# A change to a kernel

A Trainium2 kernel in raw Bass. Each change is traced through the code before it is run; then its result is given, and at the end why.

## The inputs

The reference program's inputs, by name, type and shape:

~~~text
x: float32 [8, 128, 256]
ctx_2048: float32 [8, 128, 256]
mask_Bx1x2048_fk1: float32 [8, 1, 256]
L0_attn_Wq: float32 [256, 2048]
L0_attn_Wk: float32 [256, 2048]
L0_attn_Wv: float32 [256, 4096]
L0_attn_Wo: float32 [4096, 256]
L0_attn_Wa: float32 [256, 16]
L0_attn_Wb: float32 [256, 16]
L0_attn_qcw: float32 [2048, 4]
L0_attn_qcb: float32 [2048]
L0_attn_kcw: float32 [2048, 4]
L0_attn_kcb: float32 [2048]
L0_attn_vcw: float32 [4096, 4]
L0_attn_vcb: float32 [4096]
L0_xattn_Wq: float32 [128, 128]
L0_xattn_bq: float32 [128]
L0_xattn_Wk: float32 [128, 128]
L0_xattn_bk: float32 [128]
L0_xattn_Wv: float32 [128, 128]
L0_xattn_bv: float32 [128]
L0_ffn_router_w: float32 [8, 256]
L0_ffn_shared_gate: float32 [176, 256]
L0_ffn_shared_up: float32 [176, 256]
L0_ffn_shared_down: float32 [256, 176]
L0_ffn_w_gate: float32 [8, 176, 256]
L0_ffn_w_up: float32 [8, 176, 256]
L0_ffn_w_down: float32 [8, 256, 176]
~~~

## The kernel

This version passes the check below. Parts that the changes do not touch are left out, as marked.

~~~python
from contextlib import ExitStack
import numpy as np
import concourse.bass as bass
from concourse import mybir
F32, F16, BF16 = mybir.dt.float32, mybir.dt.float16, mybir.dt.bfloat16
ACT = mybir.ActivationFunctionType
ALU = mybir.AluOpType
AX = mybir.AxisListType
P = 128
B, T, H = 8, 128, 256
CH = H // P
HK, DK, VE = 16, 128, 256
TAPS = 4
TILES = 2 + VE // P
G = 2
NB = B // G
TOK = NB * T
STEPS = HK * G
LOOPS = STEPS // 4 - 2
LEVELS = 7
XH, XD = 16, 8
NE, NI, NIH = 8, 176, 88
# ... lines 23 to 26 left out
UNITS = B * 8
LAG = 6
# ... lines 29 to 67 left out
def need(eng, sem, value):
    if isinstance(value, int) and value <= 0:
        return
    eng.wait_ge(sem, value)
# ... lines 72 to 79 left out
def build(nc, d, out):
    with ExitStack() as whole:
        def sem(name):
            return whole.enter_context(nc.semaphore(name))
        def sb(name, shape, dt, ctx=whole):
            return ctx.enter_context(nc.sbuf_tensor(name, shape, dt))
        psum = whole.enter_context(nc.psum_tensor("psum", [P, 8, 512], F32))
        bank = [psum[:, n, :] for n in range(4)]
        quad = psum[:, 4:8, :]
# ... lines 89 to 93 left out
        mv = sb("mv", [P, B, 2], F32)
        lnv = sb("lnv", [P, B], F32)
        rstd = sb("rstd", [P, B], F32)
        epsc = sb("epsc", [P, 1], F32)
        stackcol = sb("stackcol", [P, 4], F32)
        maskrow = sb("maskrow", [P, B, H], F32)
        maskcol = sb("maskcol", [P, B, 2], F32)
        wqs = sb("wqs", [P, 4, P], F32)
        wks = sb("wks", [P, 4, P], F32)
        wvt = sb("wvt", [P, P], F32)
        bvrow = sb("bvrow", [P, P], F32)
        bias5 = sb("bias5", [5, 2, 4, P], F16)
        mask5 = sb("mask5", [5, B, H], F16)
        kst = sb("kst", [P, B, 4, H], F16)
        vv = sb("vv", [P, B, 2, P], F32)
# ... lines 109 to 146 left out
        decay = lb("decay", [P, NB, 2, T], F32)
        lm = lb("lm", [P, 4, NB, 2, T], F32)
        ct = lb("ct", [P, 4, LEVELS, NB, T], F16)
        ux = lb("ux", [P, 2, NB, 2, T], F16)
        t1b = lb("t1b", [P, NB, T], F16)
        t1c = lb("t1c", [P, NB, T], F16)
        x0h = lb("x0h", [P, NB, T], F16)
        x0f = lb("x0f", [P, NB, T], F32)
        r16 = lb("r16", [P, NB, T], F16)
# ... lines 156 to 166 stand in the diff
            return sb(name, shape, dt, late)
        wgb = fb("wgb", [P, CH, NE, NI], BF16)
        wub = fb("wub", [P, CH, NE, NI], BF16)
        wdb = fb("wdb", [NIH, NE, 2, H], BF16)
        xm = fb("xm", [P, B, H], F32)
        qh = fb("qh", [P, 2, 2 * H], F16)
        qst = fb("qst", [P, 4, 2, H], F16)
        mx = fb("mx", [P, 2, 2, 4, 2], F32)
        mxs = fb("mxs", [P, 2, 2, 4, 2], F32)
        mrow = fb("mrow", [P, 2, 2, 2, 4, 32], F16)
        et = fb("et", [P, 4, 4, 2, H], F32)
        vz = fb("vz", [P, 2, 2, 4, 160], F32)
        oz = fb("oz", [P, 160], F32)
        lden = fb("lden", [P, H], F32)
# ... lines 181 to 186 stand in the diff
        sut = fb("sut", [P, CH, NI], F32)
        sdt = fb("sdt", [NIH, 2, H], F32)
        rwt = fb("rwt", [P, CH, NE], F32)
        iota8 = fb("iota8", [P, NE], F32)
        logit = fb("logit", [P, B, NE], F32)
        expl = fb("expl", [P, B, NE], F32)
        nmax = fb("nmax", [P, B], F32)
        esum = fb("esum", [P, B], F32)
        ersum = fb("ersum", [P, B], F32)
        top = fb("top", [P, B, 8], F32)
        topi = fb("topi", [P, B, 8], mybir.dt.uint32)
        topf = fb("topf", [P, B, 8], F32)
        hot = fb("hot", [P, 2, B, NE], F32)
# ... lines 200 to 208 left out
        x_loaded, consts_loaded, xattn_loaded, experts_loaded, ffn_loaded, stored = [sem(n) for n in names]
        consts_cast, eps_set, tables_loaded = sem("consts_cast"), sem("eps_set"), sem("tables_loaded")
        stats_done, aggr_done, lnvar_done, rstd_done, xn_done = [sem(n) for n in ("stats_done", "aggr_done", "lnvar_done", "rstd_done", "xn_done")]
        xt_psum, xt_high, xt_low, xt_full = [sem(n) for n in ("xt_psum", "xt_high", "xt_low", "xt_full")]
        gate_psum, gate_step, gate_act, cum_psum, gates_done = [sem(n) for n in ("gate_psum", "gate_step", "gate_act", "cum_psum", "gates_done")]
        conv_scaled, conv_set = sem("conv_scaled"), sem("conv_set")
        w_loaded, w_split, w_high = sem("w_loaded"), sem("w_split"), sem("w_high")
        wo_loaded = [sem("wo_loaded0"), sem("wo_loaded1")]
        proj, biased, tapped, silu = [sem(n) for n in ("proj", "biased", "tapped", "silu")]
        squared, norm_psum, norm_sb, norm_ln, rc_done, part_step, rows_psum, rows_sb = [sem(n) for n in (
            "squared", "norm_psum", "norm_sb", "norm_ln", "rc_done", "part_step", "rows_psum", "rows_sb")]
        exponent, decayed, kq_psum, lm_done, masked = [sem(n) for n in ("exponent", "decayed", "kq_psum", "lm_done", "masked")]
        t1b_psum, t1b_sb, uxb_psum, uxb_sb = [sem(n) for n in ("t1b_psum", "t1b_sb", "uxb_psum", "uxb_sb")]
        t1c_psum, t1c_sb, uxc_psum, uxc_sb = [sem(n) for n in ("t1c_psum", "t1c_sb", "uxc_psum", "uxc_sb")]
        x0_full, res_psum, res_sb, y0_psum, y0_sb, y_psum, y_sb, out_psum, added = [sem(n) for n in (
# ... lines 224 to 235 stand in the diff
             "eg_sig", "eg_h", "sd_psum", "de_psum", "acc_step")]
        ubank = [bank[0], bank[1]]
        ebank = [bank[2], bank[3]]
        bt, bx, ctk, cx = [quad[:, n, :] for n in range(4)]
        ybank = [cx, bt]
        rowsp = ebank[0].bitcast(BF16)[:, 0:P]
        normp = ebank[1][:, 0:2 * NB]
        pairs = [psum[:, 2 * n:2 * n + 2, :] for n in range(3)]
        avb, misc = psum[:, 6, :], psum[:, 7, :]
        order = []
        for n in range(UNITS + LAG):
            if n < UNITS:
# ... lines 248 to 258 left out
        def _(sp):
# ... lines 260 to 264 left out
            sp.dma_start(wab[:, :, 0:HK], d["L0_attn_Wa"].rearrange("(c p) n -> p c n", p=P)).then_inc(consts_loaded, 16)
            sp.dma_start(wab[:, :, HK:], d["L0_attn_Wb"].rearrange("(c p) n -> p c n", p=P)).then_inc(consts_loaded, 16)
            sp.dma_start(cw[:], d["conv_w"]).then_inc(consts_loaded, 16)
            sp.dma_start(cb[:], d["conv_b"]).then_inc(consts_loaded, 16)
            def load_w(h):
                hs_ = bass.ds(h * DK, DK)
                sp.dma_start(wraw[:, 0], d["L0_attn_Wk"].rearrange("(c p) n -> p c n", p=P)[:, :, hs_]).then_inc(w_loaded, 16)
                sp.dma_start(wraw[:, 1], d["L0_attn_Wq"].rearrange("(c p) n -> p c n", p=P)[:, :, hs_]).then_inc(w_loaded, 16)
                for v in range(2):
                    sp.dma_start(wraw[:, 2 + v], d["L0_attn_Wv"].rearrange("(c p) n -> p c n", p=P)[:, :, bass.ds(h * VE + v * P, P)]).then_inc(w_loaded, 16)
            def load_wo(h, ring):
                sp.dma_start(wo[:, ring], d["L0_attn_Wo"].rearrange("(v p) n -> p v n", p=P)[:, bass.ds(h * 2, 2), :]).then_inc(wo_loaded[ring], 16)
            def slot(k):
                a = k.at(2)
                if k.c % 2 == 0:
                    if k.i is None and k.c == -2:
# ... lines 281 to 283 left out
                    if nxt.valid():
                        need(sp, w_split, nxt.head)
                        load_w(nxt.head)
                        if nxt.c // 2 >= 2:
# ... lines 288 to 293 stand in the diff
            for dst, name in ((sgt, "shared_gate_t"), (sut, "shared_up_t"), (rwt, "router_t")):
                sp.dma_start(dst[:], d[name].rearrange("(c p) n -> p c n", p=P)).then_inc(ffn_loaded, 16)
            sp.dma_start(sdt[:], d["shared_down_t"].rearrange("(c p) n -> p c n", p=NIH)).then_inc(ffn_loaded, 16)
            sp.dma_start(iota8[:], d["iota8"]).then_inc(ffn_loaded, 16)
            for b in range(B):
                sp.wait_ge(result, b + 1)
                sp.dma_start(out_v[:, b, :], x1[:, b, :]).then_inc(stored, 16)
            sp.wait_ge(stored, 16 * B)
        @block.gpsimd
        def _(pool):
# ... lines 304 to 310 left out
            g.memset(epsc[:], EPS).then_inc(eps_set, 1)
            pool.wait_ge(consts_loaded, 16 * 7)
            g.tensor_copy(ident16[:], ident[:]).then_inc(consts_cast, 1)
# ... lines 314 to 321 stand in the diff
                if user is not None:
                    pool.wait_ge(proj, user.count(4, 8))
# ... lines 324 to 327 left out
                g.tensor_tensor(w, w, c64[:].to_broadcast([P, TILES * CH * P]), ALU.mult).then_inc(w_high, 1)
                pool.wait_ge(w_high, h * 2 + 1)
                g.tensor_tensor(wh, w, zero[:].to_broadcast([P, TILES * CH * P]), ALU.add).then_inc(w_high, 1)
                g.tensor_copy(cwh[:, ring, :, 0:TAPS], cw[:, h]).then_inc(conv_set, 1)
                g.tensor_copy(cwh[:, ring, :, TAPS], cb[:, h]).then_inc(conv_set, 1)
                pool.wait_ge(w_high, h * 2 + 2)
# ... lines 334 to 342 stand in the diff
                    if not st.valid():
                        return
                    pool.wait_ge(lm_done, st.count(2, 2))
                    need(pool, t1c_psum, st.at(-4).count(6, 6))
# ... lines 347 to 353 stand in the diff
                    g.tensor_tensor(parts[:, 0:12], rc[:], zero[:].to_broadcast([P, 12]), ALU.add).then_inc(part_step, 1)
                    pool.wait_ge(part_step, b0.count(4, 1))
                    g.tensor_tensor(rest[:], rc[:], parts[:, 0:12], ALU.subtract).then_inc(part_step, 1)
                    pool.wait_ge(part_step, b0.count(4, 2))
                    g.tensor_tensor(parts[:, 12:24], rest[:], zero[:].to_broadcast([P, 12]), ALU.add).then_inc(part_step, 1)
                    pool.wait_ge(part_step, b0.count(4, 3))
                    g.tensor_tensor(parts[:, 24:36], rest[:], parts[:, 12:24], ALU.subtract).then_inc(part_step, 1)
                if k.c % 2 == 0 and k.at(4).valid():
                    nxt = k.at(4)
# ... lines 363 to 368 stand in the diff
            pool.wait_ge(y_psum, STEPS * 2)
            pool.wait_ge(z_sb, STEPS * 2)
            pool.wait_ge(uxc_psum, STEPS * 6)
            pool.wait_ge(lm_done, STEPS * 2)
            pool.wait_ge(rows_psum, STEPS)
            pool.wait_ge(exponent, STEPS * 2)
# ... lines 375 to 388 stand in the diff
            def widen(b):
                pool.wait_ge(v_ready, 2 * b + 2)
                need(pool, o_psum, 4 * (b - 1))
                for st in range(2):
                    g.tensor_copy(vz[:, b % 2, st].rearrange("p r (g c) -> p r g c", c=40)[:, :, :, 0:XD],
                                  vv[:, b, st].rearrange("p (r g c) -> p r g c", r=4, c=XD)).then_inc(v_wide, 1)
            def split_max(h):
# ... lines 396 to 398 left out
                mr = mrow[:, h % 2].rearrange("p a g r n -> p (g r) a n")
                g.tensor_scalar(ms, m, -1.0 / WSCALE, None, ALU.mult).then_inc(max_scaled, 1)
# ... lines 401 to 403 left out
                g.tensor_tensor(mr[:, :, :, 25], ms, mr[:, :, :, 24], ALU.subtract).then_inc(max_split, 1)
            def weigh(b):
# ... lines 406 to 418 stand in the diff
                if h % 2 == 0:
                    if h // 2 + 2 < B:
# ... lines 421 to 423 left out
                    if h // 2 + 1 < B:
                        widen(h // 2 + 1)
# ... lines 426 to 442 stand in the diff
                act.wait_ge(xt_full, b + 1)
                s.activation(xth[:, :, b * T:(b + 1) * T], xt[:, :, b * T:(b + 1) * T], ACT.Copy).then_inc(xt_high, 1)
# ... lines 445 to 447 left out
            s.activation(ga[:], ga[:], ACT.Exp, scale=-1.0).then_inc(gate_act, 1)
            act.wait_ge(gate_act, 2)
            s.activation(ga[:], ga[:], ACT.Ln, bias=1.0).then_inc(gate_act, 1)
            def t1_copy(psum_sem, sb_sem, dst, src, st, upto):
                act.wait_ge(psum_sem, st.count(6, upto))
                s.activation(dst, src, ACT.Copy).then_inc(sb_sem, 1)
            def slot(k):
# ... lines 455 to 466 left out
                def bias(n):
                    if a.valid():
# ... lines 469 to 472 left out
                        s.activation(y[:, n], ubank[n % 2].rearrange("p (j t) -> p j t", j=NB), ACT.Identity,
                                     scale=cwh[:, (a.c // 2) % 2, n, TAPS - 1:TAPS],
                                     bias=cwh[:, (a.c // 2) % 2, n, TAPS:TAPS + 1]).then_inc(biased, 1)
# ... lines 476 to 490 left out
                def ycopy(hf):
                    if c.valid():
                        act.wait_ge(y_psum, c.count(2, hf + 1))
                        s.activation(pt[:, 2 * hf:2 * hf + 2], ybank[hf][:, 0:256].rearrange("p (j t) -> p j t", j=2), ACT.Copy).then_inc(y_sb, 1)
                def logs():
                    if b0.valid():
                        act.wait_ge(norm_sb, b0.count(1, 1))
                        s.activation(lnn[:], n2m[:], ACT.Ln).then_inc(norm_ln, 1)
                def rowcopy():
                    if b0.valid():
                        act.wait_ge(rows_psum, b0.count(1, 1))
                        s.activation(rows[:], rowsp, ACT.Copy).then_inc(rows_sb, 1)
                def kq_silu():
# ... lines 504 to 508 left out
                    s.activation(kq[:, r].rearrange("p j a t -> p a j t"), y[:, 0:2], ACT.Silu).then_inc(silu, 1)
                    act.wait_ge(silu, a.count(2, 1))
                    need(act, norm_psum, a.count(1, 0))
                    s.activation(sq[:], kq[:, r], ACT.Square).then_inc(squared, 1)
                def v_silu():
                    if not a.valid():
                        return
                    act.wait_ge(tapped, a.count(12, 12))
# ... lines 517 to 534 stand in the diff
                ccopy(5, 0)
                bcopy(2, 0)
                rowcopy()
                bias(1)
# ... lines 539 to 544 left out
                bias(2)
# ... lines 546 to 554 left out
                bias(3)
                k_split(3)
                ycopy(1)
# ... lines 558 to 564 stand in the diff
                s.activation(qh[:, h % 2], misc, ACT.Copy).then_inc(q_high, 1)
            def weights(n):
                gq, rp = n // 2, n % 2
                act.wait_ge(e_psum, n + 1)
                need(act, o_psum, gq - 3)
                s.activation(et[:, gq % 4, 2 * rp:2 * rp + 2].rearrange("p r a t -> p (r a t)"), pair_of("exp", n).rearrange("p r n -> p (r n)"),
                             ACT.Exp, scale=XD ** -0.5).then_inc(e_done, 1)
            def inverse(b):
                act.wait_ge(o_psum, 4 * b + 4)
                need(act, den_exp, b)
                s.activation(lden[:], avb[:, H:2 * H], ACT.Ln).then_inc(den_ln, 1)
# ... lines 576 to 594 stand in the diff
                s.activation(ft[:, :, cols], bank[b % 2][:, 0:H].rearrange("p (c t) -> p c t", c=CH), ACT.Copy).then_inc(ft_sb, 1)
                act.wait_ge(ft_sb, b + 1)
                s.activation(ftb[:, :, cols], ft[:, :, cols], ACT.Copy).then_inc(ftb_sb, 1)
            act.wait_ge(lg_max, 2)
            s.activation(expl[:], logit[:], ACT.Exp).then_inc(lg_exp, 1)
            for gr in range(G):
                for ih in range(2):
# ... lines 602 to 604 left out
                    s.activation(sigf[:, ih], quad[0:NIH, 0, :], ACT.Sigmoid).then_inc(sh_sig, 1)
                for n_ in range(NE * 2):
                    n = gr * NE * 2 + n_
# ... lines 608 to 633 stand in the diff
                v.tensor_tensor(xtl[:, :, cols], xt[:, :, cols], xth[:, :, cols], ALU.subtract).then_inc(xt_low, 1)
            dve.wait_ge(gate_psum, 1)
            v.tensor_copy(gz[:], bank[2][:, 0:B * 2 * HK]).then_inc(gate_step, 1)
# ... lines 637 to 640 left out
            v.tensor_copy(gcum[:].rearrange("p h b -> p b h"), bank[3][:, 0:B * HK].rearrange("p (b h) -> p b h", b=B)).then_inc(gates_done, 1)
            dve.wait_ge(gates_done, 1)
# ... lines 643 to 649 stand in the diff
                v.tensor_copy(biash, biasf).then_inc(bias_cast, 1)
                dve.wait_ge(mask_cast, 2)
                m5 = mask5[0:4].rearrange("p b n -> p (b n)")
                v.scalar_tensor_tensor(out=m5, in0=m5, scalar=stackcol[0:4, 3:4], in1=maskrow[0:4].rearrange("p b n -> p (b n)"), op0=ALU.mult, op1=ALU.add).then_inc(mask_ready, 1)
                dve.wait_ge(bias_cast, 1)
                v.tensor_copy(bias5[:], biash).then_inc(bias_cast, 1)
                dve.wait_ge(bias_cast, 2)
                v.scalar_tensor_tensor(out=bias5[0:4].rearrange("p k g n -> p (k g n)"), in0=biash[0:4].rearrange("p k g n -> p (k g n)"),
                                       scalar=stackcol[0:4, 2:3], in1=biasf[0:4].rearrange("p k g n -> p (k g n)"), op0=ALU.mult, op1=ALU.add).then_inc(bias_ready, 1)
            def slot(k):
# ... lines 660 to 707 left out
                def lmul(hf):
                    if b0.valid():
# ... lines 710 to 714 left out
                        v.tensor_tensor(lm[:, b0.c % 4, js].rearrange("p j a t -> p (j a t)"), ebank[hf], decay[:, js].rearrange("p j a t -> p (j a t)"), ALU.mult).then_inc(lm_done, 1)
                def add_out(hf):
                    if c.valid():
                        dve.wait_ge(out_psum, c.count(2, hf + 1))
                        bs = slice(4 * c.group + 2 * hf, 4 * c.group + 2 * hf + 2)
                        need(dve, added, c.at(-1).count(2, hf + 1))
                        v.tensor_tensor(x1[:, bs], x1[:, bs], ctk.rearrange("p (j n) -> p j n", j=2), ALU.add).then_inc(added, 1)
# ... lines 722 to 726 left out
                def terms():
# ... lines 728 to 731 left out
                    bs = slice(4 * b0.group, 4 * b0.group + 4)
                    v.scalar_tensor_tensor(out=rc[:, 0:8].rearrange("p (a j) -> p a j", a=2), in0=lnn[:], scalar=-0.5,
# ... lines 734 to 751 stand in the diff
                level_b(0, 1)
                level_b(1, 0)
# ... lines 754 to 765 stand in the diff
                level_c(6, 0)
                taps(2)
# ... lines 768 to 775 left out
                level_b(3, 1)
                taps(3)
# ... lines 778 to 784 stand in the diff
                v.tensor_tensor(q, q, misc.bitcast(F16)[:, 0:2 * H], ALU.add).then_inc(q_full, 1)
            def q_stack_(h):
                dve.wait_ge(q_high, h + 1)
                need(dve, e_psum, 4 * (h - 3))
                v.scalar_tensor_tensor(out=qst[:, h % 4].rearrange("p g n -> p (g n)"), in0=qh[:, h % 2], scalar=stackcol[:, 0:1], in1=misc,
                                       op0=ALU.mult, op1=ALU.add).then_inc(q_stack, 1)
            def maxima(n):
                h, g2, rp = n // 4, n // 2 % 2, n % 2
                dve.wait_ge(max_psum, n + 1)
# ... lines 794 to 817 stand in the diff
            dve.wait_ge(lg_psum, 1)
            dve.wait_ge(ffn_loaded, 80)
            v.tensor_copy(logit[:].rearrange("p b e -> p (b e)"), bank[2][:, 0:B * NE]).then_inc(lg_sb, 1)
# ... lines 821 to 825 left out
            v.tensor_reduce(esum[:], expl[:], AX.X, ALU.add).then_inc(route, 1)
# ... lines 827 to 829 left out
            v.tensor_tensor(expl[:], expl[:], ersum[:].unsqueeze(2).to_broadcast([P, B, NE]), ALU.mult).then_inc(route, 1)
# ... lines 831 to 876 left out
        def _(pe):
# ... lines 878 to 896 left out
            def slot(k):
# ... lines 898 to 1048 left out
                def y1(hf):
# ... lines 1050 to 1053 left out
                    for jj in range(2):
                        j = 2 * hf + jj
                        mm = t.matmul(ybank[hf][:, jj * P:(jj + 1) * P], r16[:, j], y0s[:, j], start=False, stop=True, skip_group_check=True)
                    mm.then_inc(y_psum, 1)
                def outp(hf):
# ... lines 1059 to 1061 left out
                    pe.wait_ge(z_sb, c.count(2, hf + 1))
                    if hf == 0:
                        pe.wait_ge(res_sb, c.count(2, 2))
                    else:
                        pe.wait_ge(added, c.count(2, 1))
                    for jj in range(2):
                        j = 2 * hf + jj
# ... lines 1069 to 1095 stand in the diff
                c_t1(4, 0)
                b_first(1)
                b_t1(1, 0)
# ... lines 1099 to 1143 left out
            pe.wait_ge(z_sb, STEPS * 2)
            pe.wait_ge(lm_done, STEPS * 2)
            pe.wait_ge(tapped, STEPS * 12)
# ... lines 1147 to 1167 stand in the diff
                pe.wait_ge(q_stack, h + 1)
                pair_free("max", n)
                for tt in range(2):
                    for rr in range(2):
                        ps = slice(32 * (2 * rp + rr), 32 * (2 * rp + rr) + 32)
                        mm = t.matmul(pair_of("max", n)[:, rr, tt * H:(tt + 1) * H], qst[ps, h % 4, g2, tt * P:(tt + 1) * P], kst[ps, b, gq, :], start=True, stop=True)
                mm.then_inc(max_psum, 1)
            def turn_max(h):
                pe.wait_ge(max_split, 2 * h + 2)
                need(pe, q_stack, min(h + 3, 2 * B))
                need(pe, q_full, h)
                for g2 in range(2):
                    for tt in range(2):
                        o = g2 * H + tt * P
                        mm = t.transpose(misc.bitcast(F16)[:, o:o + P], mrow[:, h % 2, tt, g2].rearrange("p r n -> p (r n)"), ident16[:])
                mm.then_inc(row_psum, 1)
            def energies(n):
                h, g2, rp = n // 4, n // 2 % 2, n % 2
                b, gq = h // 2, h % 2 * 2 + g2
                pe.wait_ge(q_full, h + 1)
                pair_free("exp", n)
                for st in range(2):
                    for rr in range(2):
# ... lines 1191 to 1228 stand in the diff
                pe.wait_ge(xn_done, 2 * B + b + 1)
                need(pe, ft_sb, b - 1)
                for c in range(CH):
                    mm = t.transpose(bank[b % 2][:, c * P:(c + 1) * P], xn[:, b, c * P:(c + 1) * P], ident[:])
                mm.then_inc(ft_psum, 1)
            for b in range(B):
                pe.wait_ge(ft_sb, b + 1)
                for c in range(CH):
                    mm = t.matmul(bank[2][:, b * NE:(b + 1) * NE], ft[:, c, b * T:(b + 1) * T], rwt[:, c, :], start=(c == 0), stop=(c == CH - 1))
# ... lines 1238 to 1284 left out
def kernel(**inputs):
# ... lines 1286 to 1304 left out
    bias = np.zeros((5, 2, 4, P), np.float32)
# ... lines 1306 to 1334 left out
~~~

## The check

Each version is built for the chip and then run in the instruction-level simulator with its race detector on. The run must end, and the outputs must be finite and agree with the reference within bounds. A version can fail by a data race, a semaphore race, a deadlock, NaN or inf, wrong values, a read of memory that it has not written, or a refusal by the build. The simulator fills memory that was never written with NaN and refuses most reads of bytes that still belong to an earlier tile.

## Change 1, to the kernel above

~~~diff
--- before.py
+++ after.py
@@ -156,11 +156,10 @@
         y0s = lb("y0s", [P, NB, T], F16)
         pt = lb("pt", [P, NB, T], F32)
         zz = lb("zz", [P, 2, NB, H], F32)
-        ctxs = ct[:, 2:4].rearrange("p r l j t -> p (r l j t)")[:, 0:2 * B * H].bitcast(F32).rearrange("p (b n) -> p b n", b=B)
-        kh = x0f[:].rearrange("p j t -> p (j t)").bitcast(F16).rearrange("p (h n) -> p h n", h=2)
-        zrow = zz[0:5].rearrange("p r j n -> p (r j n)")
-        biasf = zrow[:, 0:8 * P].rearrange("p (k g n) -> p k g n", k=2, g=4)
-        biash = zrow[:, 8 * P:12 * P].bitcast(F16).rearrange("p (k g n) -> p k g n", k=2, g=4)
+        ctxs = ct[:, 0:2].rearrange("p r l j t -> p (r l j t)")[:, 0:2 * B * H].bitcast(F32).rearrange("p (b n) -> p b n", b=B)
+        kh = y[:, 0].rearrange("p j t -> p (j t)").bitcast(F16).rearrange("p (h n) -> p h n", h=2)
+        biasf = y[0:5, 1:3].rearrange("p n j t -> p (n j t)").rearrange("p (k g n) -> p k g n", k=2, g=4)
+        biash = y[0:5, 3].rearrange("p j t -> p (j t)").bitcast(F16).rearrange("p (k g n) -> p k g n", k=2, g=4)
         loop.close()
         late = ExitStack()
         def fb(name, shape, dt):
@@ -181,6 +180,7 @@
         rden = fb("rden", [P, 2, H], F32)
         rmask = fb("rmask", [P, 2, H], F32)
         oadd = fb("oadd", [P, 2, H], F32)
+        num = fb("num", [P, 2, H], F32)
         ft = fb("ft", [P, CH, B * T], F32)
         ftb = fb("ftb", [P, CH, B * T], BF16)
         sgt = fb("sgt", [P, CH, NI], F32)
@@ -224,12 +224,12 @@
             "x0_full", "res_psum", "res_sb", "y0_psum", "y0_sb", "y_psum", "y_sb", "out_psum", "added")]
         z_psum, z_sb = sem("z_psum"), sem("z_sb")
         xdone, result = sem("xdone"), sem("result")
-        kv_names = ("ctx_masked", "mask_cast", "mask_ready", "bias_cast", "bias_ready", "k_psum", "k_high", "k_stack", "v_psum", "v_ready")
-        ctx_masked, mask_cast, mask_ready, bias_cast, bias_ready, k_psum, k_high, k_stack, v_psum, v_ready = [sem(n) for n in kv_names]
+        kv_names = ("ctx_loaded", "bias_loaded", "ctx_masked", "mask_cast", "mask_ready", "bias_cast", "bias_ready", "k_psum", "k_high", "k_stack", "v_psum", "v_ready")
+        ctx_loaded, bias_loaded, ctx_masked, mask_cast, mask_ready, bias_cast, bias_ready, k_psum, k_high, k_stack, v_psum, v_ready = [sem(n) for n in kv_names]
         x_names = ("x_masked", "q_psum", "q_high", "q_stack", "max_psum", "max_done", "max_scaled", "max_split", "row_psum", "q_full",
-                   "e_psum", "e_done", "o_psum", "den_ln", "den_exp", "den_masked", "o_scaled", "late_set", "v_wide")
+                   "e_psum", "e_done", "o_psum", "den_ln", "den_exp", "den_masked", "num_sb", "o_scaled", "late_set", "v_wide")
         (x_masked, q_psum, q_high, q_stack, max_psum, max_done, max_scaled, max_split, row_psum, q_full,
-         e_psum, e_done, o_psum, den_ln, den_exp, den_masked, o_scaled, late_set, v_wide) = [sem(n) for n in x_names]
+         e_psum, e_done, o_psum, den_ln, den_exp, den_masked, num_sb, o_scaled, late_set, v_wide) = [sem(n) for n in x_names]
         (ft_psum, ft_sb, ftb_sb, lg_psum, lg_sb, lg_max, lg_exp, route, sh_psum, sh_sig, sh_h, eg_psum, eg_sig, eg_h, sd_psum, de_psum,
          acc_step) = [sem(n) for n in (
              "ft_psum", "ft_sb", "ftb_sb", "lg_psum", "lg_sb", "lg_max", "lg_exp", "route", "sh_psum", "sh_sig", "sh_h", "eg_psum",
@@ -288,6 +288,10 @@
                             sp.wait_ge(z_psum, nxt.at(-4).count(2, 4))
                         load_wo(nxt.head, (nxt.c // 2) % 2)
             slots(sp, slot)
+            sp.wait_ge(silu, STEPS * 2)
+            sp.dma_start(biasf, d["xbias"]).then_inc(bias_loaded, 16)
+            sp.wait_ge(t1c_psum, (STEPS - 2) * 6)
+            sp.dma_start(ctxs, d["ctx_2048"].rearrange("b p s -> p b s")).then_inc(ctx_loaded, 16)
             sp.wait_ge(added, STEPS * 2)
             sp.wait_ge(tapped, STEPS * 12)
             sp.wait_ge(xdone, B)
@@ -314,8 +318,8 @@
             g.tensor_copy(identb[:], ident[:]).then_inc(consts_cast, 1)
             g.tensor_scalar(ident64[:], ident[:], 64.0, None, ALU.mult).then_inc(consts_cast, 1)
             g.tensor_scalar(cw[:], cw[:], 1.0 / WSCALE, None, ALU.mult).then_inc(conv_scaled, 1)
-            for dst, src in ((ctxs, d["ctx_2048"].rearrange("b p s -> p b s")), (maskrow[:], d["mask_row"].partition_broadcast(P)),
-                             (wks[:], d["xk"]), (wvt[:], d["xv"]), (stackcol[:], d["stackcol"]), (biasf, d["xbias"]),
+            for dst, src in ((maskrow[:], d["mask_row"].partition_broadcast(P)),
+                             (wks[:], d["xk"]), (wvt[:], d["xv"]), (stackcol[:], d["stackcol"]),
                              (bvrow[:], d["bv_row"].partition_broadcast(P)), (maskcol[:], d["mask_col"]), (wqs[:], d["xq"])):
                 g.dma_start(dst, src).then_inc(xattn_loaded, 16)
             def split(h, ring, user):
@@ -334,9 +338,6 @@
                 g.tensor_tensor(wlo[:, ring].rearrange("p n c t -> p (n c t)"), w, wh, ALU.subtract).then_inc(w_split, 1)
             pool.wait_ge(conv_scaled, 3)
             split(0, 0, None)
-            pool.wait_ge(xattn_loaded, 16 * 9)
-            for b in range(B):
-                g.tensor_tensor(ctxs[:, b], ctxs[:, b], maskrow[:, b], ALU.mult).then_inc(ctx_masked, 1)
             def slot(k):
                 b, b0 = k, k.at(1)
                 def cut(st, levels_):
@@ -347,7 +348,14 @@
                     for l in levels_:
                         g.tensor_tensor(ct[:, st.c % 4, l], lm[:, st.c % 4, :, 0, :],
                                         levels[:, l, :].unsqueeze(1).to_broadcast([P, NB, T]), ALU.mult).then_inc(masked, 1)
+                def mask_ctx(half):
+                    if k.i is None and k.c == STEPS - 1:
+                        pool.wait_ge(ctx_loaded, 16)
+                        pool.wait_ge(xattn_loaded, 16 * 7)
+                        for bb in range(4 * half, 4 * half + 4):
+                            g.tensor_tensor(ctxs[:, bb], ctxs[:, bb], maskrow[:, bb], ALU.mult).then_inc(ctx_masked, 1)
                 cut(b, range(2, 4))
+                mask_ctx(0)
                 if b0.valid():
                     pool.wait_ge(rc_done, b0.count(2, 2))
                     need(pool, rows_psum, b0.count(1, 0))
@@ -363,6 +371,7 @@
                     first = k.i is None and k.c <= -2
                     split(nxt.head, (nxt.c // 2) % 2, None if first else nxt.at(-4))
                 cut(b, range(4, LEVELS))
+                mask_ctx(1)
                 cut(b0, range(0, 2))
             slots(pool, slot)
             pool.wait_ge(added, STEPS * 2)
@@ -375,14 +384,12 @@
             pool.wait_ge(squared, STEPS)
             pool.wait_ge(masked, STEPS * LEVELS)
             pool.wait_ge(w_split, HK)
-            g.dma_start(wgb[:], d["wg_t"].rearrange("(c p) e i -> p c e i", p=P)).then_inc(experts_loaded, 16)
-            g.dma_start(wub[:], d["wu_t"].rearrange("(c p) e i -> p c e i", p=P)).then_inc(experts_loaded, 16)
-            g.dma_start(wdb[:], d["wd_t"].rearrange("e (c p) h -> p e c h", p=NIH)).then_inc(experts_loaded, 16)
-            g.memset(mrow[:], 0.0).then_inc(late_set, 1)
-            g.memset(vz[:], 0.0).then_inc(late_set, 1)
-            g.memset(oz[:], 0.0).then_inc(late_set, 1)
-            pool.wait_ge(late_set, 3)
-            g.memset(oz[:].rearrange("p (g c) -> p g c", c=40)[:, :, 0:XD], 1.0).then_inc(late_set, 1)
+            pool.wait_ge(v_psum, B)
+            pool.wait_ge(k_stack, 2 * B)
+            def load_experts():
+                g.dma_start(wgb[:], d["wg_t"].rearrange("(c p) e i -> p c e i", p=P)).then_inc(experts_loaded, 16)
+                g.dma_start(wub[:], d["wu_t"].rearrange("(c p) e i -> p c e i", p=P)).then_inc(experts_loaded, 16)
+                g.dma_start(wdb[:], d["wd_t"].rearrange("e (c p) h -> p e c h", p=NIH)).then_inc(experts_loaded, 16)
             def mask_x(b):
                 pool.wait_ge(xn_done, B + b + 1)
                 g.tensor_tensor(xm[:, b], xn[:, b], maskrow[:, b], ALU.mult).then_inc(x_masked, 1)
@@ -406,13 +413,24 @@
                 pool.wait_ge(den_exp, b + 1)
                 need(pool, o_scaled, b - 1)
                 g.tensor_tensor(rmask[:, b % 2], rden[:, b % 2], maskrow[:, b], ALU.mult).then_inc(den_masked, 1)
+                pool.wait_ge(den_masked, b + 1)
+                pool.wait_ge(num_sb, b + 1)
+                need(pool, xdone, b - 1)
+                g.tensor_tensor(oadd[:, b % 2], num[:, b % 2], rmask[:, b % 2], ALU.mult).then_inc(o_scaled, 1)
             def add_x(b):
                 pool.wait_ge(o_scaled, b + 1)
                 g.tensor_tensor(x1[:, b], x1[:, b], oadd[:, b % 2], ALU.add).then_inc(xdone, 1)
             mask_x(0)
             mask_x(1)
+            g.memset(mrow[:], 0.0).then_inc(late_set, 1)
+            g.memset(vz[:], 0.0).then_inc(late_set, 1)
+            g.memset(oz[:], 0.0).then_inc(late_set, 1)
+            pool.wait_ge(late_set, 3)
+            g.memset(oz[:].rearrange("p (g c) -> p g c", c=40)[:, :, 0:XD], 1.0).then_inc(late_set, 1)
             widen(0)
             for h in range(2 * B):
+                if h == 3:
+                    load_experts()
                 if h >= 4 and h % 2 == 0:
                     weigh(h // 2 - 2)
                 split_max(h)
@@ -426,17 +444,17 @@
             for b in (B - 2, B - 1):
                 weigh(b)
                 add_x(b)
-        def norm_act(act, n):
-            act.wait_ge(aggr_done, B * (n + 1))
+        def norm_act(act, n, bs):
+            act.wait_ge(aggr_done, (0, B, B, 2 * B)[n] + bs.stop)
             if n == 0:
                 act.wait_ge(eps_set, 1)
-            nc.scalar.activation(lnv[:], mv[:, :, 1], ACT.Ln, bias=epsc[:, 0:1]).then_inc(lnvar_done, 1)
+            nc.scalar.activation(lnv[:, bs], mv[:, bs, 1], ACT.Ln, bias=epsc[:, 0:1]).then_inc(lnvar_done, 1)
             act.wait_ge(lnvar_done, n + 1)
-            nc.scalar.activation(rstd[:], lnv[:], ACT.Exp, scale=-0.5).then_inc(rstd_done, 1)
+            nc.scalar.activation(rstd[:, bs], lnv[:, bs], ACT.Exp, scale=-0.5).then_inc(rstd_done, 1)
         @block.scalar
         def _(act):
             s = nc.scalar
-            norm_act(act, 0)
+            norm_act(act, 0, slice(0, B))
             for b in range(B):
                 act.wait_ge(xt_psum, b + 1)
                 s.activation(xt[:, :, b * T:(b + 1) * T], bank[b % 2][:, 0:H].rearrange("p (c t) -> p c t", c=CH), ACT.Copy).then_inc(xt_full, 1)
@@ -517,18 +535,23 @@
                     need(act, z_psum, a.at(-2).count(2, 2))
                     s.activation(vt[:, a.c % 2], y[:, 2:4].rearrange("p a j t -> p a (j t)"), ACT.Silu).then_inc(silu, 1)
                 def k_split(n):
-                    if k.i is None and k.c in (-2, -1):
-                        bb = (k.c + 2) * 4 + n
+                    if k.i is None and k.c >= STEPS - 1:
+                        bb = (k.c - STEPS + 1) * 4 + n
                         for hh in range(2):
                             act.wait_ge(k_psum, 2 * bb + hh + 1)
                             need(act, k_stack, 2 * bb + hh - 1)
-                            s.activation(kh[:, hh], quad[:, 2 + hh, :], ACT.Copy).then_inc(k_high, 1)
+                            s.activation(kh[:, hh], bank[2 + hh], ACT.Copy).then_inc(k_high, 1)
+                def first_norm():
+                    if k.i is None and k.c == STEPS:
+                        s.preload_act_table_set("natural_log_exp_and_others")
+                        norm_act(act, 1, slice(0, NB))
                 zcopy(0)
                 ccopy(4, 0)
                 bcopy(1, 0)
                 logs()
                 ccopy(4, 1)
                 bias(0)
+                first_norm()
                 k_split(0)
                 bcopy(1, 1)
                 zcopy(1)
@@ -558,7 +581,7 @@
                 kq_silu()
                 v_silu()
             slots(act, slot)
-            norm_act(act, 1)
+            norm_act(act, 2, slice(NB, B))
             def q_split(h):
                 act.wait_ge(q_psum, h + 1)
                 need(act, q_stack, h - 1)
@@ -576,19 +599,18 @@
                 act.wait_ge(den_ln, b + 1)
                 need(act, den_masked, b - 1)
                 s.activation(rden[:, b % 2], lden[:], ACT.Exp, scale=-1.0).then_inc(den_exp, 1)
-            s.preload_act_table_set("natural_log_exp_and_others")
             q_split(0)
             q_split(1)
             for n in range(UNITS + LAG):
                 if n >= LAG:
                     weights(n - LAG)
-                if n % 4 == 3 and n // 4 + 2 < 2 * B:
-                    q_split(n // 4 + 2)
                 m = n - LAG - 10
                 if m >= 0 and m % 8 == 0:
                     inverse(m // 8)
+                if n >= 4 and n % 4 == 0 and n // 4 + 1 < 2 * B:
+                    q_split(n // 4 + 1)
             inverse(B - 1)
-            norm_act(act, 2)
+            norm_act(act, 3, slice(0, B))
             for b in range(B):
                 act.wait_ge(ft_psum, b + 1)
                 cols = slice(b * T, (b + 1) * T)
@@ -608,26 +630,30 @@
                     act.wait_ge(eg_psum, n + 1)
                     need(act, eg_h, n - 1)
                     s.activation(sig[:, n % 2], quad[0:NIH, 2 * (n % 2), :], ACT.Sigmoid).then_inc(eg_sig, 1)
-        def norm_dve(dve, n):
+        def moments(dve, n, bs):
             v = nc.vector
-            for b in range(B):
+            done = (0, B, B, 2 * B)[n]
+            for b in range(bs.start, bs.stop):
                 if n == 0:
                     dve.wait_ge(x_loaded, 16 * B)
-                elif n == 1:
-                    dve.wait_ge(added, STEPS * 2)
+                elif n < 3:
+                    dve.wait_ge(added, (STEPS - 2 + n) * 2)
                 else:
                     dve.wait_ge(xdone, b + 1)
                 v.bn_stats(stats[:, b], x1[:, b]).then_inc(stats_done, 1)
-            for b in range(B):
-                dve.wait_ge(stats_done, n * B + b + 1)
+            for b in range(bs.start, bs.stop):
+                dve.wait_ge(stats_done, done + b + 1)
                 v.bn_aggr(mv[:, b], stats[:, b]).then_inc(aggr_done, 1)
+        def normalize(dve, n, bs):
+            v = nc.vector
             dve.wait_ge(rstd_done, n + 1)
-            for b in range(B):
+            for b in range(bs.start, bs.stop):
                 v.tensor_scalar(xn[:, b], x1[:, b], mv[:, b, 0:1], rstd[:, b:b + 1], ALU.subtract, ALU.mult).then_inc(xn_done, 1)
         @block.vector
         def _(dve):
             v = nc.vector
-            norm_dve(dve, 0)
+            moments(dve, 0, slice(0, B))
+            normalize(dve, 0, slice(0, B))
             for b in range(B):
                 cols = slice(b * T, (b + 1) * T)
                 dve.wait_ge(xt_high, b + 1)
@@ -643,7 +669,8 @@
             dve.wait_ge(gate_step, 2)
             v.tensor_tensor(gcol[:].rearrange("p h b -> p b h"), gl[:, :, HK:], gcum[:].rearrange("p h b -> p b h"), ALU.subtract).then_inc(gates_done, 1)
             def prepare_rows():
-                dve.wait_ge(xattn_loaded, 16 * 9)
+                dve.wait_ge(xattn_loaded, 16 * 7)
+                dve.wait_ge(bias_loaded, 16)
                 v.memset(mask5[:], 1.0).then_inc(mask_cast, 1)
                 dve.wait_ge(mask_cast, 1)
                 v.tensor_copy(mask5[0:4], maskrow[0:4]).then_inc(mask_cast, 1)
@@ -734,18 +761,16 @@
                                            in1=gcum[:, b0.head, bs].unsqueeze(1).to_broadcast([P, 2, NB]), op0=ALU.mult, op1=ALU.add).then_inc(rc_done, 1)
                     v.scalar_tensor_tensor(out=rc[:, 8:12], in0=lnn[:, 0], scalar=-0.5, in1=gcol[:, b0.head, bs], op0=ALU.mult, op1=ALU.add).then_inc(rc_done, 1)
                 def kv_stack(n):
-                    if not (k.i is None and k.c in (-2, -1)):
-                        return
-                    bb = (k.c + 2) * 4 + n
-                    if bb == 0:
-                        prepare_rows()
+                    if not (k.i is None and k.c >= STEPS - 1):
+                        return
+                    bb = (k.c - STEPS + 1) * 4 + n
                     for hh in range(2):
                         dve.wait_ge(k_high, 2 * bb + hh + 1)
                         v.scalar_tensor_tensor(out=kst[:, bb, 2 * hh:2 * hh + 2].rearrange("p g n -> p (g n)"), in0=kh[:, hh], scalar=stackcol[:, 1:2],
-                                               in1=quad[:, 2 + hh, :], op0=ALU.mult, op1=ALU.add).then_inc(k_stack, 1)
+                                               in1=bank[2 + hh], op0=ALU.mult, op1=ALU.add).then_inc(k_stack, 1)
                     dve.wait_ge(v_psum, bb + 1)
                     for st in range(2):
-                        v.scalar_tensor_tensor(out=vv[:, bb, st], in0=bvrow[:], scalar=maskcol[:, bb, st:st + 1], in1=quad[:, 0, st * P:(st + 1) * P],
+                        v.scalar_tensor_tensor(out=vv[:, bb, st], in0=bvrow[:], scalar=maskcol[:, bb, st:st + 1], in1=bank[0][:, st * P:(st + 1) * P],
                                                op0=ALU.mult, op1=ALU.add).then_inc(v_ready, 1)
                 level_b(0, 0)
                 floor()
@@ -754,12 +779,18 @@
                 terms()
                 level_c(4, 0)
                 taps(0)
+                if k.i is None and k.c == STEPS - 2:
+                    prepare_rows()
+                if k.i is None and k.c == STEPS:
+                    moments(dve, 1, slice(0, NB))
                 kv_stack(0)
                 level_b(1, 1)
                 level_c(4, 1)
                 level_b(2, 0)
                 level_c(5, 0)
                 taps(1)
+                if k.i is None and k.c == STEPS:
+                    normalize(dve, 1, slice(0, NB))
                 kv_stack(1)
                 level_c(5, 1)
                 level_b(2, 1)
@@ -778,7 +809,7 @@
                 kv_stack(3)
                 add_out(1)
             slots(dve, slot)
-            norm_dve(dve, 1)
+            moments(dve, 2, slice(NB, B))
             def q_full_(h):
                 dve.wait_ge(row_psum, h + 1)
                 q = qst[:, h % 4].rearrange("p g n -> p (g n)")
@@ -794,24 +825,25 @@
                 need(dve, max_scaled, h - 1)
                 v.tensor_reduce(mx[:, h % 2, g2, 2 * rp:2 * rp + 2].rearrange("p r a -> p (r a)"),
                                 pair_of("max", n).rearrange("p r (a s) -> p (r a) s", a=2), AX.X, ALU.max).then_inc(max_done, 1)
-            def scale_out(b):
-                dve.wait_ge(den_masked, b + 1)
+            def copy_num(b):
                 dve.wait_ge(o_psum, 4 * b + 4)
-                need(dve, xdone, b - 1)
-                v.tensor_tensor(oadd[:, b % 2], avb[:, 0:H], rmask[:, b % 2], ALU.mult).then_inc(o_scaled, 1)
+                need(dve, o_scaled, b - 1)
+                v.tensor_copy(num[:, b % 2], avb[:, 0:H]).then_inc(num_sb, 1)
             q_stack_(0)
+            normalize(dve, 2, slice(NB, B))
             q_stack_(1)
             for n in range(UNITS + LAG + 12):
                 if n < UNITS:
                     maxima(n)
+                m = n - LAG - 10
+                if m >= 0 and m % 8 == 0 and m // 8 < B:
+                    copy_num(m // 8)
                 if n % 4 == 1 and 1 <= n // 4 <= 2 * B:
                     q_full_(n // 4 - 1)
-                if n % 4 == 3 and n // 4 + 2 < 2 * B:
-                    q_stack_(n // 4 + 2)
-                m = n - LAG - 11
-                if m >= 0 and m % 8 == 0 and m // 8 < B:
-                    scale_out(m // 8)
-            norm_dve(dve, 2)
+                if n >= 4 and n % 4 == 0 and n // 4 + 1 < 2 * B:
+                    q_stack_(n // 4 + 1)
+            moments(dve, 3, slice(0, B))
+            normalize(dve, 3, slice(0, B))
             for b in range(B):
                 dve.wait_ge(xn_done, 2 * B + b + 1)
                 v.tensor_tensor(x1[:, b], x1[:, b], xn[:, b], ALU.add).then_inc(acc_step, 1)
@@ -1069,27 +1101,26 @@
                         mm = t.matmul(ctk[:, jj * H:(jj + 1) * H], pt[:, j], zz[:, c.c % 2, j], start=True, stop=True)
                     mm.then_inc(out_psum, 1)
                 def kv(n):
-                    if not (k.i is None and k.c in (-2, -1)):
-                        return
-                    bb = (k.c + 2) * 4 + n
+                    if not (k.i is None and k.c >= STEPS - 1):
+                        return
+                    bb = (k.c - STEPS + 1) * 4 + n
                     pe.wait_ge(ctx_masked, bb + 1)
                     if bb == 0:
                         pe.wait_ge(mask_ready, 1)
                         pe.wait_ge(bias_ready, 1)
+                        pe.wait_ge(lm_done, STEPS * 2)
+                        pe.wait_ge(z_sb, STEPS * 2 - 1)
                     for hh in range(2):
                         need(pe, k_stack, 2 * (bb - 1) + hh + 1)
                         for g2 in range(2):
-                            o = quad[:, 2 + hh, g2 * H:(g2 + 1) * H]
+                            o = bank[2 + hh][:, g2 * H:(g2 + 1) * H]
                             t.matmul(o, wks[:, 2 * hh + g2], ctxs[:, bb], start=True, stop=False)
                             mm = t.matmul(o, bias5[:, 1, 2 * hh + g2], mask5[:, bb], start=False, stop=True)
                         mm.then_inc(k_psum, 1)
                     need(pe, v_ready, 2 * bb)
                     for st in range(2):
-                        mm = t.matmul(quad[:, 0, st * P:(st + 1) * P], ctxs[:, bb, st * P:(st + 1) * P], wvt[:], start=True, stop=True)
+                        mm = t.matmul(bank[0][:, st * P:(st + 1) * P], ctxs[:, bb, st * P:(st + 1) * P], wvt[:], start=True, stop=True)
                     mm.then_inc(v_psum, 1)
-                if k.i is None and k.c == 0:
-                    pe.wait_ge(v_ready, 2 * B)
-                    pe.wait_ge(k_stack, 2 * B)
                 b_first(0)
                 z(0)
                 norms()
@@ -1147,21 +1178,24 @@
             pe.wait_ge(added, STEPS * 2)
             pe.wait_ge(y_sb, STEPS * 2)
             pe.wait_ge(uxb_sb, STEPS * 8)
+            pe.wait_ge(v_ready, 2 * B)
+            pe.wait_ge(k_stack, 2 * B)
             def pair_free(kind, n):
                 user = freed(kind, n)
                 if user is not None:
                     pe.wait_ge(max_done if user[0] == "max" else e_done, user[1] + 1)
-            def q_proj(h):
+            def q_proj(h, g2):
                 b, hh = h // 2, h % 2
-                pe.wait_ge(x_masked, b + 1)
-                need(pe, q_stack, h)
-                if h >= 3:
-                    pe.wait_ge(q_full, h - 2)
-                for g2 in range(2):
-                    o = misc[:, g2 * H:(g2 + 1) * H]
-                    t.matmul(o, wqs[:, 2 * hh + g2], xm[:, b], start=True, stop=False)
-                    mm = t.matmul(o, bias5[0:4, 0, 2 * hh + g2], mask5[0:4, b], start=False, stop=True)
-                mm.then_inc(q_psum, 1)
+                if g2 == 0:
+                    pe.wait_ge(x_masked, b + 1)
+                    need(pe, q_stack, h)
+                    if h >= 3:
+                        pe.wait_ge(q_full, h - 2)
+                o = misc[:, g2 * H:(g2 + 1) * H]
+                t.matmul(o, wqs[:, 2 * hh + g2], xm[:, b], start=True, stop=False)
+                mm = t.matmul(o, bias5[0:4, 0, 2 * hh + g2], mask5[0:4, b], start=False, stop=True)
+                if g2 == 1:
+                    mm.then_inc(q_psum, 1)
             def top_scores(n):
                 h, g2, rp = n // 4, n // 2 % 2, n % 2
                 b, gq = h // 2, h % 2 * 2 + g2
@@ -1191,38 +1225,41 @@
                         ps = slice(32 * (2 * rp + rr), 32 * (2 * rp + rr) + 32)
                         mm = t.matmul(pair_of("exp", n)[:, rr, st * H:(st + 1) * H], kst[ps, b, gq, st * P:(st + 1) * P], qst[ps, h % 4, g2, :], start=True, stop=True)
                 mm.then_inc(e_psum, 1)
-            def values(gn):
+            def values(gn, st):
                 b, gq = gn // 4, gn % 4
-                pe.wait_ge(e_done, 2 * gn + 2)
-                if gq == 0:
-                    pe.wait_ge(v_wide, 2 * b + 2)
-                    need(pe, o_scaled, b)
-                    need(pe, den_ln, b)
-                    if b == 0:
-                        pe.wait_ge(late_set, 4)
-                for st in range(2):
-                    for r in range(4):
-                        ps = slice(32 * r, 32 * r + 32)
-                        t.matmul(avb[ps, 0:H], vz[:, b % 2, st, r, 32 * gq:32 * gq + 32], et[:, gn % 4, r, st], start=(gq == 0 and st == 0), stop=False, skip_group_check=True)
-                    for r in range(4):
-                        ps = slice(32 * r, 32 * r + 32)
-                        mm = t.matmul(avb[ps, H:2 * H], oz[:, 32 * gq:32 * gq + 32], et[:, gn % 4, r, st], start=False, stop=(gq == 3 and st == 1), skip_group_check=True)
-                mm.then_inc(o_psum, 1)
-            q_proj(0)
-            q_proj(1)
-            for n in range(UNITS + LAG):
+                if st == 0:
+                    pe.wait_ge(e_done, 2 * gn + 2)
+                    if gq == 0:
+                        pe.wait_ge(v_wide, 2 * b + 2)
+                        need(pe, num_sb, b)
+                        need(pe, den_ln, b)
+                        if b == 0:
+                            pe.wait_ge(late_set, 4)
+                for r in range(4):
+                    ps = slice(32 * r, 32 * r + 32)
+                    t.matmul(avb[ps, 0:H], vz[:, b % 2, st, r, 32 * gq:32 * gq + 32], et[:, gn % 4, r, st], start=(gq == 0 and st == 0), stop=False, skip_group_check=True)
+                for r in range(4):
+                    ps = slice(32 * r, 32 * r + 32)
+                    mm = t.matmul(avb[ps, H:2 * H], oz[:, 32 * gq:32 * gq + 32], et[:, gn % 4, r, st], start=False, stop=(gq == 3 and st == 1), skip_group_check=True)
+                if st == 1:
+                    mm.then_inc(o_psum, 1)
+            for h in range(2):
+                for g2 in range(2):
+                    q_proj(h, g2)
+            for n in range(UNITS + LAG + 3):
                 if n < UNITS:
                     top_scores(n)
-                if n >= LAG:
+                if LAG <= n < UNITS + LAG:
                     energies(n - LAG)
+                m = n - LAG - 3
+                if m >= 0:
+                    values(m // 2, m % 2)
                 if n % 4 == 1 and 1 <= n // 4 <= 2 * B:
                     turn_max(n // 4 - 1)
                 if n % 4 == 3 and n // 4 + 2 < 2 * B:
-                    q_proj(n // 4 + 2)
-                m = n - LAG - 3
-                if m >= 0 and m % 2 == 0:
-                    values(m // 2)
-            values(4 * B - 1)
+                    q_proj(n // 4 + 2, 0)
+                if n >= 4 and n % 4 == 0 and n // 4 + 1 < 2 * B:
+                    q_proj(n // 4 + 1, 1)
             pe.wait_ge(ffn_loaded, 80)
             pe.wait_ge(experts_loaded, 48)
             for b in range(B):
~~~

### Trace

1. Hunks in order.
 - Aliases: `ctxs` moves to `ct[:, 0:2]`, `kh` to `y[:, 0]`, `biasf` to `y[0:5, 1:3]`, `biash` to `y[0:5, 3]`.
 - New late buffer `num` (2 KiB per partition); new semaphores `ctx_loaded`, `bias_loaded`, `num_sb`.
 - SP loads bias and ctx after its slots. Pool has 7 early DMAs on `xattn_loaded`; `mask_ctx` runs in slot 31; the expert load moves to h == 3 and the memsets move after `mask_x(1)`.
 - `weigh` also multiplies `num` by `rmask`.
 - Norms split into n = 0..3. k/v work moves to slots 31 and 32, on banks 0, 2, 3.
 - DVE `copy_num` replaces `scale_out`. ACT, DVE and PE reorder `q_split`, `q_stack_`, and split `q_proj` and `values`.

2. Shapes. STEPS = 32. `ct[:, 0:2]` has 2*7*4*128 = 7168 F16 elements and ctxs takes 4096. `biasf` takes 1024 values, two `y[:, n]` planes of 512. `kh` and `biash` take 1024 F16 each, one plane of 512 if `y` is F32; its declaration is left out. The planes are disjoint.

3. Is `ct[:, 0:2]` free when the DMA starts? Rings 0 and 1 last hold steps 28 and 29. `sp.wait_ge(t1c_psum, (STEPS - 2) * 6)` is 180, through step 29. Pool's own reuse guard is `t1c_psum, st.at(-4).count(6, 6)`, the same event. Steps 30 and 31 use rings 2 and 3. Closed.

4. Is `y` free? `silu` reaches 64 after both Silu calls of step 31, in slot 29. The bias DMA waits for 64. `kh` is written after `k_psum`, which follows `mask_ready`, then `bias_loaded`, then silu 64. Ordered.

5. Does slot 30 or 31 lock? DVE slot 30 waits `bias_loaded`, fed by ACT slot 29. Pool slot 31 waits `ctx_loaded`, fed by step 29's t1c. `xattn_loaded` is 16*7 for exactly seven listed DMAs. PE `kv(0)` needs lm_done 64 (step 31 is b0 in slot 30) and z_sb 63, the first copy in ACT slot 31. PE kv(0..3) in slot 31 need ctx_masked 1..4, all from `mask_ctx(0)`. No cycle appears, though the slot generator and z's body are left out.

6. k/v banks. kv with bb = 0: banks 2 and 3 are released by lm_done 64, bank 0 by z_sb 63. bb = 4: k_stack 7 and 8, v_ready 8, from slot 31. bb = 7: k_stack 13 and 14, v_ready 14. ACT reads bank 2+hh before k_high, DVE afterwards, so those two readers are ordered. Closed.

7. Norm counts. n=1: added 62 covers step 30, group 0, so x1[0:4] is final. aggr waits are 8, 12, 16, 24; the `done` bases 0, 8, 8, 16 agree. xn_done reaches 8, 12, 16, 24; `mask_x` asks for 9..16 and the ft transposes for 17..24. In slot 32 ACT `first_norm` waits only for DVE `moments`, which sits before `kv_stack(0)`. DVE `normalize` then waits rstd_done 2. No cycle.

8. Late buffers overlap closed loop buffers. Pool adds v_psum 8 and k_stack 16 before its first late write; PE waits v_ready 16 and k_stack 16 before q_proj. ACT and DVE late writes follow PE work. Expert DMAs come later on Pool. The memsets precede `widen(0)` with late_set 3 awaited. `num` adds 2048 bytes; the total cannot be formed, and growth is small.

9. `q_proj` halves. n=3 writes misc's first half for h=2, n=4 the second. The first accumulation group is closed before the second start=True clears bits, and values remain. turn_max(0) comes at n=5 and needs q_stack 3, made by DVE at n=4. The last halves are n=55 and n=56 for h=15. No reader enters between halves, since q_stack h and, for h >= 3, q_full h-2 were awaited, and q_split(h) waits for q_psum, which only the second half increments. Closed.

10. `values` split. m = n-9 runs 0..63, giving values(31, 1) last, o_psum 32. First batch: values(3, 1) at PE n=16. ACT n=16 runs inverse(0), DVE n=16 copy_num(0), both waiting o_psum 4. values(4, 0) at n=17 waits num_sb 1 and den_ln 1. Middle: copy_num(3) at n=40 needs o_scaled 2, from weigh(1) at Pool h=6, which waits copy_num(1) at n=24. Last: copy_num(7) at n=72, inside 82. No cycle.

11. `num`, `rmask`, `oadd` rings. copy_num(b) needs o_scaled b-1, so product b-2 is done. `oadd` needs xdone b-1. Pool waits den_masked b+1 before reading rmask, and its operands are all SBUF. Closed.

12. Who else is in `avb`'s bank? `avb` is `psum[:, 6, :]`, one 2 KiB bank. ACT `inverse` waits `o_psum, 4 * b + 4` and reads `avb[:, H:2 * H]`. The removed `scale_out` waited `den_masked, b + 1` before reading `avb[:, 0:H]`; den_masked follows den_exp, which follows den_ln, so ACT's read had ended. The new `copy_num` waits `o_psum, 4 * b + 4` and `o_scaled, b - 1`. For b=0 the second is skipped. Does anything else order the two reads?

13. For b=0, DVE between n=15 and n=16 runs maxima(16), which depends on PE's top_scores(16), before values(3, 1) on PE's queue. ACT's den_ln 1 is not awaited by DVE before `copy_num`. In the other direction `inverse` waits only o_psum and den_exp b before its `Ln`. One increment of o_psum releases both, and each reads all 128 partitions of bank 6, columns 0..255 and 256..511. Nothing orders them, for every b.

14. The Trainium skill's PSUM page says two different engines on one bank and quadrant at once collide, ScalarE read against VectorE read included, also at disjoint columns, with wrong data for the readers. The ordering that prevented this went with `den_masked`. Whether the simulator's detector counts two reads is not shown by any printed line. The PE side stays guarded by num_sb and den_ln.

15. Weighing. Moved aliases, counts and reordered queues close. The one open place is bank 6: ACT `inverse(b)` and DVE `copy_num(b)`, released by the same o_psum value. It is first met at b=0 in the attention phase. The forecast is an unordered bank access, tempered by the chance that read against read is not reported, in which case values stay right and the version passes.

Verdict before the run: it fails with a data race (chance of passing: 46 in 100).

### Result

The version failed with a data race.

~~~text
PsumBankConflict: PSUM bank conflict (core 0): Activation READ(psum) and the earlier DVE READ(psum) both use PSUM bank 6, partitions 0-31, and nothing orders them: the earlier instruction is DVE instruction #1244 and engine Activation is only synchronized with DVE instructions through #1242.
Prior Instruction I-4196 : DVE TensorCopy wait:S[o_psum]>=4 out=[dt.float32@num_set:[[512, 128], [1, 256]]] in=[dt.float32@psum_set+3072:[[4096, 128], [1, 256]]]  update:S[num_sb]++1
Current Instruction I-2113 : ACT Activation wait:S[o_psum]>=4 out=[dt.float32@lden_set:[[256, 128], [1, 256]]] in=[dt.float32@psum_set+3328:[[4096, 128], [1, 256]], 0, 1, 0] func=ActivationFunctionType.Ln  update:S[den_ln]++1
~~~

## Trying a fix

Steps 12 and 13 found it: in bank 6, DVE #1244 is `copy_num(0)` reading offset 3072, and ACT I-2113 is the `Ln` of `inverse(0)` reading offset 3328, both released by `o_psum` 4. `copy_num` must wait for `den_ln` b + 1, restoring the old order.

~~~diff
--- before.py
+++ after.py
@@ -827,4 +827,5 @@
                                 pair_of("max", n).rearrange("p r (a s) -> p (r a) s", a=2), AX.X, ALU.max).then_inc(max_done, 1)
             def copy_num(b):
+                dve.wait_ge(den_ln, b + 1)
                 dve.wait_ge(o_psum, 4 * b + 4)
                 need(dve, o_scaled, b - 1)
~~~

The copy now follows ACT's read for every b, and PE refills the bank only after `num_sb` and `den_ln`. `inverse(b)` needs `den_masked` only up to b - 1 and energies whose `q_full` DVE made earlier, so no cycle appears; `copy_num(7)` waits for the last `inverse`. No count or space changes. The remaining risk is a later fault hidden by this one, in the reordered queues or the normalization after the loop. Chance of passing: 82 in 100.

The patched version passed the check.

The run confirms that `copy_num` may wait for `den_ln` without a lock and that no second fault was hidden; the patched version was not run on a chip. The patch cures the fault and keeps every part of the change. It gives up some freedom: DVE's copy, and the `q_stack_` and `maxima` work queued behind it, now stand behind ACT's `Ln`. A wait for `num_sb` in `inverse` would order the same two reads the other way; it was not run.

## Why change 1 failed

The deciding rule is in the Trainium skill's PSUM page: two engines on one bank and quadrant at the same time collide, reads against reads and disjoint columns included. The page measured wrong data and status 1004 for such overlaps, so a chip would be harmed whenever the reads overlap (not run). Before the change, `dve.wait_ge(den_masked, b + 1)` in `scale_out` kept DVE's read behind ACT's.

The trace in hindsight. The forecast of the trace was right. Steps 12 and 13 decided it and hold: `values(3, 1)` comes at PE n=16, and `inverse(0)` and `copy_num(0)` both come at n=16 of their own loops. The doubt in step 14, whether two reads count, is settled by the message: READ against READ is reported. Step 5's placement of the `z_sb` copy in slot 31 and step 2's F32 `y` rest on left-out lines. The pass of the patched version, which keeps the moved aliases and split norms, supports their closing in the simulator but settles nothing about the chip.

To carry over. When a change replaces a PSUM access and drops its wait, check whether that wait also separated it from another engine's read or write in the same bank and quadrant; a shared producer semaphore does not order its two waiters against each other, and disjoint columns do not help.
